# A change to a kernel

A Trainium2 kernel in Tile for eight cores. Each change is traced through the code before it is run; then its result is given, and at the end why.

## The inputs

From the reference program:

~~~python
kernel_name = 'mk_adj_preln_d2_adj_r2_bf4812'
~~~

The reference program's inputs, by name, type and shape, before any split over the cores:

~~~text
x: bfloat16 [8192, 128]
adj: bfloat16 [8192, 8192]
L0_gnn_h: bfloat16 [8192, 128]
L1_gnn_W_msg: bfloat16 [128, 128]
L1_gnn_b_msg: bfloat16 [128]
L1_gnn_W_ih: bfloat16 [384, 128]
L1_gnn_W_hh: bfloat16 [384, 128]
L1_gnn_b_ih: bfloat16 [384]
L1_gnn_b_hh: bfloat16 [384]
~~~

## The kernel

This version passes the check below.

~~~python
from concourse import mybir
import concourse.bass as bass
BF = mybir.dt.bfloat16
F32 = mybir.dt.float32
ACT = mybir.ActivationFunctionType
ALU = mybir.AluOpType
CORES = ("core_a", "core_b", "hbm")
def input_shard_spec():
    return {"adj": (CORES, None), "x": (CORES, None), "L0_gnn_h": (CORES, None)}
def kernel(tc, ins, outs):
    nc = tc.nc
    adj, x, h = ins["adj"], ins["x"], ins["L0_gnn_h"]
    out = outs[0]
    def rows(ap):
        return ap.rearrange("(p t) f -> p (t f)", t=8)
    adj_v = adj.rearrange("(m b e) (R q k) -> b R e q m k", m=128, b=4, e=2, R=8, q=4)
    out_v = out.rearrange("(R p b e) f -> b p R (e f)", R=8, p=128, b=4, e=2)
    with (
        tc.sbuf_pool(name="big", bufs=1) as big,
        tc.sbuf_pool(name="land", bufs=6) as land,
        tc.sbuf_pool(name="const", bufs=1) as cp,
        tc.sbuf_pool(name="work", bufs=2) as wp,
        tc.psum_pool(name="psl1", bufs=1) as psl1,
        tc.psum_pool(name="psl0", bufs=1) as psl0,
        tc.psum_pool(name="psg", bufs=2) as psg,
        tc.psum_pool(name="pst", bufs=1) as pst,
    ):
        T = [big.tile([128, 32, 256], F32, name=f"T{b}") for b in range(4)]
        H0 = [big.tile([128, 8, 512], BF, name=f"H0_{k}") for k in range(2)]
        H1 = [big.tile([128, 8, 256], BF, name=f"H1_{b}") for b in range(4)]
        Y = [H0[b // 2][:, :, (b % 2) * 256 : (b % 2) * 256 + 256] for b in range(4)]
        xo = cp.tile([128, 1024], BF, name="xo")
        nc.sync.dma_start(out=xo[:], in_=rows(x))
        ho = cp.tile([128, 1024], BF, name="ho")
        nc.scalar.dma_start(out=ho[:], in_=rows(h))
        eps = cp.tile([128, 1], F32, name="eps")
        nc.vector.memset(eps[:], 1e-5)
        def layernorm_relu(src, dst, n):
            st = wp.tile([128, n, 6], F32, name=f"st{n}")
            mv = wp.tile([128, n, 2], F32, name=f"mv{n}")
            for t in range(n):
                nc.vector.bn_stats(out=st[:, t, :], in_=src[:, t, :])
            for t in range(n):
                nc.vector.bn_aggr(out=mv[:, t, :], in_=st[:, t, :])
            sd = wp.tile([128, n], F32, name=f"sd{n}")
            nc.scalar.activation(sd[:], mv[:, :, 1], ACT.Sqrt, bias=eps[:])
            rs = wp.tile([128, n], F32, name=f"rs{n}")
            nc.vector.reciprocal(out=rs[:], in_=sd[:])
            nm = wp.tile([128, n], F32, name=f"nm{n}")
            nc.vector.scalar_tensor_tensor(
                out=nm[:], in0=mv[:, :, 0], scalar=-1.0, in1=rs[:], op0=ALU.mult, op1=ALU.mult
            )
            for t in range(n):
                nc.scalar.activation(
                    dst[:, t, :], src[:, t, :], ACT.Relu, bias=nm[:, t : t + 1], scale=rs[:, t : t + 1]
                )
        h0 = cp.tile([128, 8, 128], BF, name="h0")
        xo_t = xo[:].rearrange("p (t f) -> p t f", t=8)
        ho_t = ho[:].rearrange("p (t f) -> p t f", t=8)
        with tc.collective(
            replica_groups=[list(range(8))],
            shared_outs=[t[:] for t in H0 + H1],
            sems=10,
        ) as cc:
            def gather(k, dst, src):
                n = cc.remote_dma_broadcast_einops(dst, src, remote_sem=cc.sems[k], repeat="R p c -> S p R c")
                cc.wait_inc(cc.sems[k], n, acquire=[dst])
            for k in range(2):
                layernorm_relu(xo_t[:, 4 * k : 4 * k + 4, :], h0[:, 4 * k : 4 * k + 4, :], 4)
                gather(k, H0[k][:], h0[:, 4 * k : 4 * k + 4, :].rearrange("p t f -> p (t f)"))
            idf = cp.tile([128, 128], F32, name="idf")
            nc.gpsimd.memset(idf[:], 0.0)
            nc.gpsimd.affine_select(
                out=idf[:], in_=idf[:], compare_op=ALU.not_equal, fill=1.0, base=0,
                pattern=[[-1, 128]], channel_multiplier=1,
            )
            idb = cp.tile([128, 128], BF, name="idb")
            nc.vector.tensor_copy(out=idb[:], in_=idf[:])
            wn = cp.tile([128, 7, 128], BF, name="wn")
            nc.scalar.dma_start(out=wn[:, 0, :], in_=ins["L1_gnn_W_msg"][:, :])
            nc.scalar.dma_start(out=wn[:, 1:4, :], in_=ins["L1_gnn_W_ih"].rearrange("(t p) f -> p t f", p=128))
            nc.scalar.dma_start(out=wn[:, 4:7, :], in_=ins["L1_gnn_W_hh"].rearrange("(t p) f -> p t f", p=128))
            bmsg = cp.tile([128, 1], BF, name="bmsg")
            nc.scalar.dma_start(out=bmsg[:], in_=ins["L1_gnn_b_msg"].rearrange("(p o) -> p o", o=1))
            bmsgf = cp.tile([128, 1], F32, name="bmsgf")
            nc.vector.tensor_copy(out=bmsgf[:], in_=bmsg[:])
            bb = cp.tile([128, 512], BF, name="bb")
            nc.vector.memset(bb[:], 0.0)
            b_ih = ins["L1_gnn_b_ih"].rearrange("(o p) -> o p", o=1)
            b_hh = ins["L1_gnn_b_hh"].rearrange("(o p) -> o p", o=1)
            nc.scalar.dma_start(out=bb[0:1, 0:384], in_=b_ih)
            nc.scalar.dma_start(out=bb[1:2, 0:256], in_=b_hh[:, 0:256])
            nc.scalar.dma_start(out=bb[1:2, 384:512], in_=b_hh[:, 256:384])
            ones = cp.tile([128, 128], BF, name="ones")
            nc.vector.memset(ones[:], 0.0)
            nc.vector.memset(ones[0:2, :], 1.0)
            wt = cp.tile([128, 8, 128], BF, name="wt")
            nc.vector.memset(wt[:, 4, :], 0.0)
            for t in range(7):
                tp = pst.tile([128, 256], F32, name="tp")
                tpb = tp[:].bitcast(BF)[:, 0:128]
                nc.tensor.transpose(tpb, wn[:, t, :], idb[:])
                nc.vector.tensor_copy(out=wt[:, t if t < 4 else t + 1, :], in_=tpb)
            wihT = wt[:, 1:5, :].rearrange("p t f -> p (t f)")
            whhT = wt[:, 5:8, :].rearrange("p t f -> p (t f)")
            base = cp.tile([128, 8, 128], F32, name="base")
            nc.vector.scalar_tensor_tensor(
                out=base[:], in0=ho_t, scalar=0.1, in1=xo_t, op0=ALU.mult, op1=ALU.add
            )
            x1 = base
            h1 = cp.tile([128, 8, 128], BF, name="h1")
            h1T = cp.tile([128, 8, 128], BF, name="h1T")
            acc1 = [psl1.tile([128, 256], F32, name=f"acc1_{b}") for b in range(4)]
            def adjT(b, R, c, e):
                return T[b][:, 4 * R + c, :].bitcast(BF).rearrange("p (i e) -> p i e", e=2)[:, :, e]
            def load(b, R):
                for e in range(2):
                    A = land.tile([128, 4, 256], BF, name="A")
                    nc.sync.dma_start(out=A[:], in_=adj_v[b, R, e])
                    nc.vector.transpose(
                        out=T[b][:, 4 * R : 4 * R + 4, 128 * e : 128 * e + 128].rearrange("p c (r s) -> p s c r", s=4),
                        in_=A[:].rearrange("p s k -> p (s k)").bitcast(F32).rearrange("p (s r c) -> p s c r", s=4, c=4),
                    )
            def l0_mm(b, R, acc):
                for c in range(4):
                    for e in range(2):
                        t = 2 * c + e
                        nc.tensor.matmul(
                            acc[:], lhsT=H0[t // 4][:, R, (t % 4) * 128 : (t % 4) * 128 + 128], rhs=adjT(b, R, c, e),
                            start=(R == 0 and t == 0), stop=(R == 7 and t == 7),
                        )
            def l0_post(b, acc):
                agg = wp.tile([128, 256], F32, name="agg")
                nc.scalar.activation(agg[:], acc[:], ACT.Copy, scale=0.9)
                tp = pst.tile([128, 256], F32, name="tp")
                for e in range(2):
                    nc.tensor.transpose(tp[:, e * 128 : e * 128 + 128], agg[:, e * 128 : e * 128 + 128], idf[:])
                xb = x1[:, 2 * b : 2 * b + 2, :]
                nc.vector.tensor_add(
                    out=xb, in0=base[:, 2 * b : 2 * b + 2, :], in1=tp[:].rearrange("p (t f) -> p t f", t=2)
                )
                hb = h1[:, 2 * b : 2 * b + 2, :]
                layernorm_relu(xb, hb, 2)
                gather(2 + b, H1[b][:], hb.rearrange("p t f -> p (t f)"))
            def h1_transposes(b):
                tp = pst.tile([128, 256], F32, name="tp")
                tpb = tp[:].bitcast(BF)[:, 0:256]
                for e in range(2):
                    nc.tensor.transpose(tpb[:, e * 128 : e * 128 + 128], h1[:, 2 * b + e, :], idb[:])
                nc.scalar.copy(out=h1T[:, 2 * b : 2 * b + 2, :].rearrange("p t f -> p (t f)"), in_=tpb)
            seen = [0] * 4
            def l1_mm(c, b):
                for R in range(8):
                    for e in range(2):
                        nc.tensor.matmul(
                            acc1[b][:], lhsT=H1[c][:, R, e * 128 : e * 128 + 128], rhs=adjT(b, R, c, e),
                            start=(seen[b] == 0), stop=(seen[b] == 63),
                        )
                        seen[b] += 1
            def l1_post(b):
                aggb = wp.tile([128, 256], BF, name="aggb")
                nc.scalar.copy(out=aggb[:], in_=acc1[b][:])
                mp = pst.tile([128, 256], F32, name="tp")
                nc.tensor.matmul(mp[:], lhsT=wt[:, 0, :], rhs=aggb[:], start=True, stop=True)
                msg = wp.tile([128, 256], BF, name="msg")
                nc.scalar.activation(msg[:], mp[:], ACT.Relu, bias=bmsgf[:])
                yb = wp.tile([128, 2, 128], BF, name="yb")
                for e in range(2):
                    t = 2 * b + e
                    g = psg.tile([128, 512], F32, name="g")
                    m = msg[:, e * 128 : e * 128 + 128]
                    hT = h1T[:, t, :]
                    nc.tensor.matmul(g[:], lhsT=ones[:], rhs=bb[:], start=True, stop=False)
                    nc.tensor.matmul(g[:, 0:256], lhsT=hT, rhs=whhT[:, 0:256], start=False, stop=False, skip_group_check=True)
                    nc.tensor.matmul(g[:, 384:512], lhsT=hT, rhs=whhT[:, 256:384], start=False, stop=False, skip_group_check=True)
                    nc.tensor.matmul(g[:], lhsT=m, rhs=wihT, start=False, stop=True)
                    rz = wp.tile([128, 256], F32, name="rz")
                    nc.scalar.activation(rz[:], g[:, 0:256], ACT.Sigmoid)
                    n1 = wp.tile([128, 128], F32, name="n1")
                    nc.vector.tensor_mul(out=n1[:], in0=rz[:, 0:128], in1=g[:, 384:512])
                    n2 = wp.tile([128, 128], F32, name="n2")
                    nc.vector.tensor_add(out=n2[:], in0=n1[:], in1=g[:, 256:384])
                    nn = wp.tile([128, 128], F32, name="nn")
                    nc.scalar.activation(nn[:], n2[:], ACT.Tanh)
                    zc = wp.tile([128, 128], F32, name="zc")
                    nc.gpsimd.tensor_scalar(out=zc[:], in0=rz[:, 128:256], scalar1=-1.0, scalar2=1.0, op0=ALU.mult, op1=ALU.add)
                    w1 = wp.tile([128, 128], F32, name="w1")
                    nc.gpsimd.tensor_mul(out=w1[:], in0=rz[:, 128:256], in1=h1[:, t, :])
                    w2 = wp.tile([128, 128], F32, name="w2")
                    nc.gpsimd.tensor_add(out=w2[:], in0=w1[:], in1=x1[:, t, :])
                    p1 = wp.tile([128, 128], F32, name="p1")
                    nc.vector.tensor_mul(out=p1[:], in0=nn[:], in1=zc[:])
                    nc.vector.tensor_add(out=yb[:, e, :], in0=p1[:], in1=w2[:])
                gather(6 + b, Y[b], yb[:].rearrange("p t f -> p (t f)"))
                nc.sync.dma_start(out=out_v[b], in_=Y[b])
            ahead = [(b, R) for b in range(4) for R in range(8)]
            def load_next(n):
                for _ in range(n):
                    if ahead:
                        load(*ahead.pop(0))
            load_next(3)
            with tc.manual_schedule(engines={mybir.EngineType.PE}):
                post = None
                fill = {2: [(0, 0), (0, 1)], 3: [(1, 0), (1, 1), (0, 2)]}
                for b in range(4):
                    acc = psl0.tile([128, 256], F32, name="acc0")
                    todo = list(fill.get(b, []))
                    for R in range(8):
                        load_next(1 if R < 7 else 0)
                        l0_mm(b, R, acc)
                        if R == 4 and b > 0:
                            h1_transposes(b - 1)
                        if R % 3 == 2 and todo:
                            l1_mm(*todo.pop(0))
                    for td in todo:
                        l1_mm(*td)
                    l0_post(b, acc)
                    load_next(1)
                done = [c for v in fill.values() for c in v]
                first = [(c, b) for c in range(3) for b in range(4) if (c, b) not in done]
                for i, cb in enumerate(first):
                    l1_mm(*cb)
                    if i == 2:
                        h1_transposes(3)
                for b in range(4):
                    l1_mm(3, b)
                    if b > 0:
                        l1_post(b - 1)
                l1_post(3)
~~~

## The check

Each version is built for the chip and then run in the instruction-level simulator with its race detector on. The run must end, and the outputs must be finite and agree with the reference within bounds. A version can fail by a data race, a semaphore race, a deadlock, NaN or inf, wrong values, a read of memory that it has not written, or a refusal by the build. The simulator fills memory that was never written with NaN and refuses most reads of bytes that still belong to an earlier tile. Tile gives a tile its slot at its first write; tiles of one tag take their slots in the order in which the code first writes them, while other ready work may be reordered; a deadlock over slots is found when the kernel is built.

## Change 1, to the kernel above

~~~diff
--- before.py
+++ after.py
@@ -4,6 +4,7 @@
 F32 = mybir.dt.float32
 ACT = mybir.ActivationFunctionType
 ALU = mybir.AluOpType
+ENG = mybir.EngineType
 CORES = ("core_a", "core_b", "hbm")
 def input_shard_spec():
     return {"adj": (CORES, None), "x": (CORES, None), "L0_gnn_h": (CORES, None)}
@@ -17,100 +18,108 @@
     out_v = out.rearrange("(R p b e) f -> b p R (e f)", R=8, p=128, b=4, e=2)
     with (
         tc.sbuf_pool(name="big", bufs=1) as big,
-        tc.sbuf_pool(name="land", bufs=6) as land,
+        tc.sbuf_pool(name="land", bufs=5) as land,
         tc.sbuf_pool(name="const", bufs=1) as cp,
         tc.sbuf_pool(name="work", bufs=2) as wp,
         tc.psum_pool(name="psl1", bufs=1) as psl1,
-        tc.psum_pool(name="psl0", bufs=1) as psl0,
+        tc.psum_pool(name="psl0", bufs=2) as psl0,
         tc.psum_pool(name="psg", bufs=2) as psg,
-        tc.psum_pool(name="pst", bufs=1) as pst,
+        tc.psum_pool(name="pst", bufs=2) as pst,
     ):
         T = [big.tile([128, 32, 256], F32, name=f"T{b}") for b in range(4)]
         H0 = [big.tile([128, 8, 512], BF, name=f"H0_{k}") for k in range(2)]
         H1 = [big.tile([128, 8, 256], BF, name=f"H1_{b}") for b in range(4)]
         Y = [H0[b // 2][:, :, (b % 2) * 256 : (b % 2) * 256 + 256] for b in range(4)]
-        xo = cp.tile([128, 1024], BF, name="xo")
-        nc.sync.dma_start(out=xo[:], in_=rows(x))
-        ho = cp.tile([128, 1024], BF, name="ho")
-        nc.scalar.dma_start(out=ho[:], in_=rows(h))
-        eps = cp.tile([128, 1], F32, name="eps")
-        nc.vector.memset(eps[:], 1e-5)
-        def layernorm_relu(src, dst, n):
+        xo = cp.tile([128, 8, 128], BF, name="xo")
+        nc.sync.dma_start(out=xo[:].rearrange("p t f -> p (t f)"), in_=rows(x))
+        ho = cp.tile([128, 8, 128], BF, name="ho")
+        eps = cp.tile([128, 4], F32, name="eps")
+        mhalf = cp.tile([128, 4], F32, name="mhalf")
+        warm = cp.tile([128, 1], F32, name="warm")
+        nc.gpsimd.memset(mhalf[:], -0.5)
+        def rstd_of(mv, n):
+            rs = wp.tile([128, n], F32, name=f"rs{n}")
+            nc.gpsimd.tensor_scalar_add(out=rs[:], in0=mv[:, :, 1], scalar1=1e-5)
+            rp = wp.tile([128, n], F32, name=f"rp{n}")
+            nc.gpsimd.tensor_tensor(out=rp[:], in0=rs[:], in1=mhalf[:, 0:n], op=ALU.pow)
+            nm = wp.tile([128, n], F32, name=f"nm{n}")
+            nc.gpsimd.tensor_mul(out=nm[:], in0=mv[:, :, 0], in1=rp[:])
+            nn = wp.tile([128, n], F32, name=f"nn{n}")
+            nc.gpsimd.tensor_scalar_mul(out=nn[:], in0=nm[:], scalar1=-1.0)
+            return rp, nn
+        def stats(src, n):
             st = wp.tile([128, n, 6], F32, name=f"st{n}")
             mv = wp.tile([128, n, 2], F32, name=f"mv{n}")
             for t in range(n):
                 nc.vector.bn_stats(out=st[:, t, :], in_=src[:, t, :])
             for t in range(n):
                 nc.vector.bn_aggr(out=mv[:, t, :], in_=st[:, t, :])
-            sd = wp.tile([128, n], F32, name=f"sd{n}")
-            nc.scalar.activation(sd[:], mv[:, :, 1], ACT.Sqrt, bias=eps[:])
-            rs = wp.tile([128, n], F32, name=f"rs{n}")
-            nc.vector.reciprocal(out=rs[:], in_=sd[:])
-            nm = wp.tile([128, n], F32, name=f"nm{n}")
-            nc.vector.scalar_tensor_tensor(
-                out=nm[:], in0=mv[:, :, 0], scalar=-1.0, in1=rs[:], op0=ALU.mult, op1=ALU.mult
-            )
-            for t in range(n):
-                nc.scalar.activation(
-                    dst[:, t, :], src[:, t, :], ACT.Relu, bias=nm[:, t : t + 1], scale=rs[:, t : t + 1]
-                )
+            return mv
         h0 = cp.tile([128, 8, 128], BF, name="h0")
-        xo_t = xo[:].rearrange("p (t f) -> p t f", t=8)
-        ho_t = ho[:].rearrange("p (t f) -> p t f", t=8)
-        with tc.collective(
-            replica_groups=[list(range(8))],
-            shared_outs=[t[:] for t in H0 + H1],
-            sems=10,
-        ) as cc:
+        with (
+            tc.collective(
+                replica_groups=[list(range(8))], shared_outs=[t[:] for t in H0 + H1], sems=10
+            ) as cc,
+            tc.manual_schedule(engines={ENG.PE, ENG.DVE, ENG.Activation, ENG.Pool}),
+        ):
             def gather(k, dst, src):
                 n = cc.remote_dma_broadcast_einops(dst, src, remote_sem=cc.sems[k], repeat="R p c -> S p R c")
                 cc.wait_inc(cc.sems[k], n, acquire=[dst])
+            nc.vector.memset(warm[:], 0.0)
+            nc.scalar.activation(warm[:], warm[:], ACT.Sigmoid)
+            mvs = [stats(xo[:, 4 * k : 4 * k + 4, :], 4) for k in range(2)]
             for k in range(2):
-                layernorm_relu(xo_t[:, 4 * k : 4 * k + 4, :], h0[:, 4 * k : 4 * k + 4, :], 4)
-                gather(k, H0[k][:], h0[:, 4 * k : 4 * k + 4, :].rearrange("p t f -> p (t f)"))
+                rp, nn = rstd_of(mvs[k], 4)
+                hk = h0[:, 4 * k : 4 * k + 4, :]
+                for t in range(4):
+                    nc.vector.tensor_scalar(
+                        out=hk[:, t, :], in0=xo[:, 4 * k + t, :], scalar1=rp[:, t : t + 1], scalar2=nn[:, t : t + 1],
+                        op0=ALU.mult, op1=ALU.add,
+                    )
+                nc.vector.tensor_scalar_max(out=hk, in0=hk, scalar1=0.0)
+                gather(k, H0[k][:], hk.rearrange("p t f -> p (t f)"))
+            wn = cp.tile([128, 7, 128], BF, name="wn")
+            bmsg = cp.tile([128, 1], BF, name="bmsg")
+            bmsgf = cp.tile([128, 1], F32, name="bmsgf")
+            bb = cp.tile([128, 512], BF, name="bb")
+            ones = cp.tile([128, 128], BF, name="ones")
+            wt = cp.tile([128, 8, 128], BF, name="wt")
             idf = cp.tile([128, 128], F32, name="idf")
+            idb = cp.tile([128, 128], BF, name="idb")
             nc.gpsimd.memset(idf[:], 0.0)
             nc.gpsimd.affine_select(
                 out=idf[:], in_=idf[:], compare_op=ALU.not_equal, fill=1.0, base=0,
                 pattern=[[-1, 128]], channel_multiplier=1,
             )
-            idb = cp.tile([128, 128], BF, name="idb")
-            nc.vector.tensor_copy(out=idb[:], in_=idf[:])
-            wn = cp.tile([128, 7, 128], BF, name="wn")
-            nc.scalar.dma_start(out=wn[:, 0, :], in_=ins["L1_gnn_W_msg"][:, :])
-            nc.scalar.dma_start(out=wn[:, 1:4, :], in_=ins["L1_gnn_W_ih"].rearrange("(t p) f -> p t f", p=128))
-            nc.scalar.dma_start(out=wn[:, 4:7, :], in_=ins["L1_gnn_W_hh"].rearrange("(t p) f -> p t f", p=128))
-            bmsg = cp.tile([128, 1], BF, name="bmsg")
-            nc.scalar.dma_start(out=bmsg[:], in_=ins["L1_gnn_b_msg"].rearrange("(p o) -> p o", o=1))
-            bmsgf = cp.tile([128, 1], F32, name="bmsgf")
-            nc.vector.tensor_copy(out=bmsgf[:], in_=bmsg[:])
-            bb = cp.tile([128, 512], BF, name="bb")
-            nc.vector.memset(bb[:], 0.0)
+            nc.gpsimd.memset(bb[:], 0.0)
+            nc.gpsimd.memset(ones[:], 0.0)
+            nc.gpsimd.memset(ones[0:2, :], 1.0)
+            nc.gpsimd.memset(wt[:, 4, :], 0.0)
+            nc.gpsimd.dma_start(out=ho[:].rearrange("p t f -> p (t f)"), in_=rows(h))
+            nc.gpsimd.dma_start(out=wn[:, 0, :], in_=ins["L1_gnn_W_msg"][:, :])
+            nc.gpsimd.dma_start(out=wn[:, 1:4, :], in_=ins["L1_gnn_W_ih"].rearrange("(t p) f -> p t f", p=128))
+            nc.gpsimd.dma_start(out=wn[:, 4:7, :], in_=ins["L1_gnn_W_hh"].rearrange("(t p) f -> p t f", p=128))
+            nc.gpsimd.dma_start(out=bmsg[:], in_=ins["L1_gnn_b_msg"].rearrange("(p o) -> p o", o=1))
             b_ih = ins["L1_gnn_b_ih"].rearrange("(o p) -> o p", o=1)
             b_hh = ins["L1_gnn_b_hh"].rearrange("(o p) -> o p", o=1)
-            nc.scalar.dma_start(out=bb[0:1, 0:384], in_=b_ih)
-            nc.scalar.dma_start(out=bb[1:2, 0:256], in_=b_hh[:, 0:256])
-            nc.scalar.dma_start(out=bb[1:2, 384:512], in_=b_hh[:, 256:384])
-            ones = cp.tile([128, 128], BF, name="ones")
-            nc.vector.memset(ones[:], 0.0)
-            nc.vector.memset(ones[0:2, :], 1.0)
-            wt = cp.tile([128, 8, 128], BF, name="wt")
-            nc.vector.memset(wt[:, 4, :], 0.0)
-            for t in range(7):
-                tp = pst.tile([128, 256], F32, name="tp")
-                tpb = tp[:].bitcast(BF)[:, 0:128]
-                nc.tensor.transpose(tpb, wn[:, t, :], idb[:])
-                nc.vector.tensor_copy(out=wt[:, t if t < 4 else t + 1, :], in_=tpb)
+            nc.gpsimd.dma_start(out=bb[0:1, 0:384], in_=b_ih)
+            nc.gpsimd.dma_start(out=bb[1:2, 0:256], in_=b_hh[:, 0:256])
+            nc.gpsimd.dma_start(out=bb[1:2, 384:512], in_=b_hh[:, 256:384])
             wihT = wt[:, 1:5, :].rearrange("p t f -> p (t f)")
             whhT = wt[:, 5:8, :].rearrange("p t f -> p (t f)")
+            def weight_transposes():
+                for t in range(7):
+                    tp = pst.tile([128, 256], F32, name="tp")
+                    tpb = tp[:].bitcast(BF)[:, 0:128]
+                    nc.tensor.transpose(tpb, wn[:, t, :], idb[:])
+                    nc.scalar.copy(out=wt[:, t if t < 4 else t + 1, :], in_=tpb)
+                nc.scalar.copy(out=bmsgf[:], in_=bmsg[:])
             base = cp.tile([128, 8, 128], F32, name="base")
-            nc.vector.scalar_tensor_tensor(
-                out=base[:], in0=ho_t, scalar=0.1, in1=xo_t, op0=ALU.mult, op1=ALU.add
-            )
             x1 = base
             h1 = cp.tile([128, 8, 128], BF, name="h1")
             h1T = cp.tile([128, 8, 128], BF, name="h1T")
-            acc1 = [psl1.tile([128, 256], F32, name=f"acc1_{b}") for b in range(4)]
+            acc1t = [psl1.tile([128, 512], F32, name=f"acc1_{b}") for b in range(2)]
+            acc1 = [acc1t[b % 2][:, (b // 2) * 256 : (b // 2) * 256 + 256] for b in range(4)]
             def adjT(b, R, c, e):
                 return T[b][:, 4 * R + c, :].bitcast(BF).rearrange("p (i e) -> p i e", e=2)[:, :, e]
             def load(b, R):
@@ -122,16 +131,16 @@
                         in_=A[:].rearrange("p s k -> p (s k)").bitcast(F32).rearrange("p (s r c) -> p s c r", s=4, c=4),
                     )
             def l0_mm(b, R, acc):
-                for c in range(4):
-                    for e in range(2):
-                        t = 2 * c + e
-                        nc.tensor.matmul(
-                            acc[:], lhsT=H0[t // 4][:, R, (t % 4) * 128 : (t % 4) * 128 + 128], rhs=adjT(b, R, c, e),
-                            start=(R == 0 and t == 0), stop=(R == 7 and t == 7),
-                        )
-            def l0_post(b, acc):
+                for t in range(8):
+                    nc.tensor.matmul(
+                        acc[:], lhsT=H0[t // 4][:, R, (t % 4) * 128 : (t % 4) * 128 + 128], rhs=adjT(b, R, t // 2, t % 2),
+                        start=(R == 0 and t == 0), stop=(R == 7 and t == 7),
+                    )
+            def post_copy(b, acc):
                 agg = wp.tile([128, 256], F32, name="agg")
                 nc.scalar.activation(agg[:], acc[:], ACT.Copy, scale=0.9)
+                return agg
+            def post_rest(b, agg):
                 tp = pst.tile([128, 256], F32, name="tp")
                 for e in range(2):
                     nc.tensor.transpose(tp[:, e * 128 : e * 128 + 128], agg[:, e * 128 : e * 128 + 128], idf[:])
@@ -140,7 +149,9 @@
                     out=xb, in0=base[:, 2 * b : 2 * b + 2, :], in1=tp[:].rearrange("p (t f) -> p t f", t=2)
                 )
                 hb = h1[:, 2 * b : 2 * b + 2, :]
-                layernorm_relu(xb, hb, 2)
+                rp, nn = rstd_of(stats(xb, 2), 2)
+                for t in range(2):
+                    nc.scalar.activation(hb[:, t, :], xb[:, t, :], ACT.Relu, bias=nn[:, t : t + 1], scale=rp[:, t : t + 1])
                 gather(2 + b, H1[b][:], hb.rearrange("p t f -> p (t f)"))
             def h1_transposes(b):
                 tp = pst.tile([128, 256], F32, name="tp")
@@ -153,77 +164,113 @@
                 for R in range(8):
                     for e in range(2):
                         nc.tensor.matmul(
-                            acc1[b][:], lhsT=H1[c][:, R, e * 128 : e * 128 + 128], rhs=adjT(b, R, c, e),
-                            start=(seen[b] == 0), stop=(seen[b] == 63),
+                            acc1[b], lhsT=H1[c][:, R, e * 128 : e * 128 + 128], rhs=adjT(b, R, c, e),
+                            start=(seen[b] == 0 and b < 2), stop=(seen[b] == 63), skip_group_check=True,
                         )
                         seen[b] += 1
-            def l1_post(b):
+            def gru_pre(b):
+                gs = []
+                for e in range(2):
+                    g = psg.tile([128, 512], F32, name="g")
+                    hT = h1T[:, 2 * b + e, :]
+                    nc.tensor.matmul(g[:], lhsT=ones[:], rhs=bb[:], start=True, stop=False)
+                    nc.tensor.matmul(g[:, 0:256], lhsT=hT, rhs=whhT[:, 0:256], start=False, stop=False, skip_group_check=True)
+                    nc.tensor.matmul(g[:, 384:512], lhsT=hT, rhs=whhT[:, 256:384], start=False, stop=False, skip_group_check=True)
+                    gs.append(g)
+                return gs
+            def l1_agg(b):
                 aggb = wp.tile([128, 256], BF, name="aggb")
-                nc.scalar.copy(out=aggb[:], in_=acc1[b][:])
+                nc.scalar.copy(out=aggb[:], in_=acc1[b])
+                return aggb
+            def l1_msg(b, aggb):
                 mp = pst.tile([128, 256], F32, name="tp")
                 nc.tensor.matmul(mp[:], lhsT=wt[:, 0, :], rhs=aggb[:], start=True, stop=True)
                 msg = wp.tile([128, 256], BF, name="msg")
                 nc.scalar.activation(msg[:], mp[:], ACT.Relu, bias=bmsgf[:])
+                return msg
+            def l1_gates(b, gs, msg):
+                for e in range(2):
+                    nc.tensor.matmul(gs[e][:], lhsT=msg[:, e * 128 : e * 128 + 128], rhs=wihT, start=False, stop=True)
                 yb = wp.tile([128, 2, 128], BF, name="yb")
+                rz, zc, w2, n2, nn, p1 = [
+                    [wp.tile([128, w], F32, name=f"{nm}{e}") for e in range(2)]
+                    for nm, w in (("rz", 256), ("zc", 128), ("w2", 128), ("n2", 128), ("nn", 128), ("p1", 128))
+                ]
+                for e in range(2):
+                    nc.scalar.activation(rz[e][:], gs[e][:, 0:256], ACT.Sigmoid)
+                    nc.vector.tensor_mul(out=n2[e][:], in0=rz[e][:, 0:128], in1=gs[e][:, 384:512])
+                    nc.vector.tensor_add(out=n2[e][:], in0=n2[e][:], in1=gs[e][:, 256:384])
+                for e in range(2):
+                    nc.scalar.activation(nn[e][:], n2[e][:], ACT.Tanh)
                 for e in range(2):
                     t = 2 * b + e
-                    g = psg.tile([128, 512], F32, name="g")
-                    m = msg[:, e * 128 : e * 128 + 128]
-                    hT = h1T[:, t, :]
-                    nc.tensor.matmul(g[:], lhsT=ones[:], rhs=bb[:], start=True, stop=False)
-                    nc.tensor.matmul(g[:, 0:256], lhsT=hT, rhs=whhT[:, 0:256], start=False, stop=False, skip_group_check=True)
-                    nc.tensor.matmul(g[:, 384:512], lhsT=hT, rhs=whhT[:, 256:384], start=False, stop=False, skip_group_check=True)
-                    nc.tensor.matmul(g[:], lhsT=m, rhs=wihT, start=False, stop=True)
-                    rz = wp.tile([128, 256], F32, name="rz")
-                    nc.scalar.activation(rz[:], g[:, 0:256], ACT.Sigmoid)
-                    n1 = wp.tile([128, 128], F32, name="n1")
-                    nc.vector.tensor_mul(out=n1[:], in0=rz[:, 0:128], in1=g[:, 384:512])
-                    n2 = wp.tile([128, 128], F32, name="n2")
-                    nc.vector.tensor_add(out=n2[:], in0=n1[:], in1=g[:, 256:384])
-                    nn = wp.tile([128, 128], F32, name="nn")
-                    nc.scalar.activation(nn[:], n2[:], ACT.Tanh)
-                    zc = wp.tile([128, 128], F32, name="zc")
-                    nc.gpsimd.tensor_scalar(out=zc[:], in0=rz[:, 128:256], scalar1=-1.0, scalar2=1.0, op0=ALU.mult, op1=ALU.add)
-                    w1 = wp.tile([128, 128], F32, name="w1")
-                    nc.gpsimd.tensor_mul(out=w1[:], in0=rz[:, 128:256], in1=h1[:, t, :])
-                    w2 = wp.tile([128, 128], F32, name="w2")
-                    nc.gpsimd.tensor_add(out=w2[:], in0=w1[:], in1=x1[:, t, :])
-                    p1 = wp.tile([128, 128], F32, name="p1")
-                    nc.vector.tensor_mul(out=p1[:], in0=nn[:], in1=zc[:])
-                    nc.vector.tensor_add(out=yb[:, e, :], in0=p1[:], in1=w2[:])
+                    nc.vector.tensor_scalar(out=zc[e][:], in0=rz[e][:, 128:256], scalar1=-1.0, scalar2=1.0, op0=ALU.mult, op1=ALU.add)
+                    nc.vector.tensor_mul(out=w2[e][:], in0=rz[e][:, 128:256], in1=h1[:, t, :])
+                    nc.vector.tensor_add(out=w2[e][:], in0=w2[e][:], in1=x1[:, t, :])
+                for e in range(2):
+                    nc.vector.tensor_mul(out=p1[e][:], in0=nn[e][:], in1=zc[e][:])
+                    nc.vector.tensor_add(out=yb[:, e, :], in0=p1[e][:], in1=w2[e][:])
                 gather(6 + b, Y[b], yb[:].rearrange("p t f -> p (t f)"))
                 nc.sync.dma_start(out=out_v[b], in_=Y[b])
             ahead = [(b, R) for b in range(4) for R in range(8)]
-            def load_next(n):
+            def load_next(n=1):
                 for _ in range(n):
                     if ahead:
                         load(*ahead.pop(0))
-            load_next(3)
-            with tc.manual_schedule(engines={mybir.EngineType.PE}):
-                post = None
-                fill = {2: [(0, 0), (0, 1)], 3: [(1, 0), (1, 1), (0, 2)]}
-                for b in range(4):
+            fill = {17: [(0, 0)], 20: [(0, 1)], 25: [(1, 0)], 28: [(1, 1)]}
+            done = [c for v in fill.values() for c in v]
+            load_next(4)
+            nc.vector.tensor_copy(out=idb[:], in_=idf[:])
+            load_next(4)
+            nc.vector.scalar_tensor_tensor(out=base[:], in0=ho[:], scalar=0.1, in1=xo[:], op0=ALU.mult, op1=ALU.add)
+            agg = None
+            for k in range(32):
+                b, R = divmod(k, 8)
+                if R == 0:
                     acc = psl0.tile([128, 256], F32, name="acc0")
-                    todo = list(fill.get(b, []))
-                    for R in range(8):
-                        load_next(1 if R < 7 else 0)
-                        l0_mm(b, R, acc)
-                        if R == 4 and b > 0:
-                            h1_transposes(b - 1)
-                        if R % 3 == 2 and todo:
-                            l1_mm(*todo.pop(0))
-                    for td in todo:
-                        l1_mm(*td)
-                    l0_post(b, acc)
-                    load_next(1)
-                done = [c for v in fill.values() for c in v]
-                first = [(c, b) for c in range(3) for b in range(4) if (c, b) not in done]
-                for i, cb in enumerate(first):
+                lead = {0: 10, 1: 9}.get(b, 9)
+                while ahead and 32 - len(ahead) < min(32, k + (3 if b == 0 else 2)):
+                    load_next()
+                l0_mm(b, R, acc)
+                if b > 0 and R == 0:
+                    post_rest(b - 1, agg)
+                if b == 1 and R == 2:
+                    weight_transposes()
+                if b > 0 and R == 4:
+                    h1_transposes(b - 1)
+                for cb in fill.get(k, []):
                     l1_mm(*cb)
-                    if i == 2:
-                        h1_transposes(3)
-                for b in range(4):
-                    l1_mm(3, b)
-                    if b > 0:
-                        l1_post(b - 1)
-                l1_post(3)
+                if R == 7:
+                    agg = post_copy(b, acc)
+            todo = [(c, b) for b in range(4) for c in range(3) if (c, b) not in done]
+            l1_mm(*todo.pop(0))
+            post_rest(3, agg)
+            early = [cb for cb in todo if cb[0] < 2]
+            for cb in early[:3]:
+                l1_mm(*cb)
+                todo.remove(cb)
+            h1_transposes(3)
+            pend = None
+            for b in range(4):
+                for cb in [cb for cb in todo if cb[1] == b]:
+                    l1_mm(*cb)
+                    if pend:
+                        l1_gates(*pend)
+                        pend = None
+                if b == 0:
+                    for cb in [cb for cb in todo if cb[1] == 3][:2]:
+                        l1_mm(*cb)
+                        todo.remove(cb)
+                gs = gru_pre(b)
+                l1_mm(3, b)
+                if pend:
+                    l1_gates(*pend)
+                aggb = l1_agg(b)
+                if b < 3:
+                    nxt = [cb for cb in todo if cb[1] == b + 1]
+                    if nxt:
+                        l1_mm(*nxt[0])
+                        todo.remove(nxt[0])
+                msg = l1_msg(b, aggb)
+                pend = (b, gs, msg)
+            l1_gates(*pend)
~~~

### Trace

1. The hunks, in order.
 - `ENG` alias. `land` goes 6 to 5 slots, `psl0` and `pst` 1 to 2 banks each.
 - `xo`, `ho` become 3-D tiles. `eps` is widened and no longer written. `mhalf` and `warm` are added.
 - LayerNorm is split into `stats` (DVE) and `rstd_of` (Pool, `ALU.pow`).
 - The manual schedule now covers PE, DVE, Activation and Pool, from the first gather on.
 - Constants and weight loads move to Pool. Weight transposes move into the loop at `b == 1 and R == 2`.
 - `acc1` becomes two banks holding two halves each, with `start` only for `b < 2`.
 - `l0_post` is split into `post_copy` and `post_rest`.
 - `l1_post` is split into `gru_pre`, `l1_agg`, `l1_msg`, `l1_gates`. The `g` tiles (tag `g`, `psg` with 2 slots) now live across these calls.
 - The main loop is flattened to `k` in 0..31, and the tail uses `todo` and `pend`.

2. PSUM space. `psl1` takes 2 banks, `psl0` 2, `psg` 2 and `pst` 2, a total of 8 of 8. It fits exactly.

3. SBUF bytes per partition.
 - `big`: T 4 × 32768, H0 2 × 8192, H1 4 × 4096, total 163840.
 - `land`: 5 × 2048 = 10240.
 - `const`: 20224 for the large tiles plus about 160 for five small ones, 20384.
 - `work`, per slot: agg 1024, aggb, msg and yb 1536, rz0 and rz1 2048, ten 512-byte tiles 5120, small ones about 480. That is 10208, twice 20416.
 - The sum is 214880. The Trainium skill's SBUF page gives approximately 208 KiB usable, 212992, after the descriptor scratch. The sum is about 1.9 KB above. The old version by the same count is 211616, which fits. This is a serious suspicion, but the page's figure is approximate and the exact allocator limit is not printed. It stays open.

4. Operands of `rstd_of`. `mv`, `rs`, `mhalf`, `rp` are all SBUF, so Pool touches no PSUM. `mhalf` is written by `nc.gpsimd.memset(mhalf[:], -0.5)` before its first read. The Trainium skill does not say whether Pool accepts `pow`; nothing printed refuses it. `eps` has no reader left, so its missing write harms nothing. `warm` is written before its activation.

5. Shared `acc1` banks. Bank 0 holds b=0 and b=2, bank 1 holds b=1 and b=3. Does a later group lose its sum? The first matmuls are `(0,0)` at k=17 and `(0,1)` at k=20, with start. Groups 2 and 3 begin only in the tail, with `start` false. The PSUM page says first_mm clears the bits of the whole bank and a clear bit means overwrite; the halves use disjoint columns. PE keeps code order, so the sums are right. `l1_agg` reading one half while PE writes the other is within one tile, and the bank tracker serializes it.

6. Loads. Eight loads precede k=0. At k=6 the test is 8 < 9, so one load follows; at k=7, 9 < 10, one more; from k=8 the target is k+2. `l0_mm` at k needs k+1 loads, always met. At k=30 the target is 32 and nothing is left after. Each `A` is freed by its own DVE transpose, so five slots only limit depth.

7. Does the ordered DVE or Activation stream close a cycle in the main loop? At k=8, `post_rest(0)` needs `agg` from `post_copy` at k=7, emitted earlier. Its DVE add follows the PE transposes, Pool follows DVE, and the Relu follows Pool. `weight_transposes` writes seven `tp` tiles over two slots, each released by an Activation copy just after its transpose. None of these waits points forward.

8. The tail's lists by hand. `done` is (0,0), (0,1), (1,0), (1,1). `todo` starts as (2,0), (2,1), (0,2), (1,2), (2,2), (0,3), (1,3), (2,3). `todo.pop(0)` issues (2,0). `early` is (0,2), (1,2), (0,3), (1,3); its first three are issued and removed. Left: (2,1), (2,2), (1,3), (2,3).

9. Trip b=0. No pair has b=0 and `pend` is None. The `b == 0` branch issues (1,3) and (2,3) and removes them. `gs = gru_pre(0)` first-writes two `g` tiles, filling both slots of `psg`. `l1_mm(3, 0)` brings `seen[0]` to 64. Then `nxt = [(2,1)]`, which is issued and removed. `pend = (0, gs, msg)`.

10. Trip b=1. `todo` is now [(2,2)]. The loop `for cb in [cb for cb in todo if cb[1] == b]` is empty, and the flush `if pend: l1_gates(*pend)` sits inside that loop. Is `pend` flushed anywhere else before new `g` tiles? The next executed line is `gs = gru_pre(b)`, which first-writes a third `g` with `nc.tensor.matmul(g[:], lhsT=ones[:], ...)`. Only after `l1_mm(3, b)` comes `if pend: l1_gates(*pend)`.

11. Slots of `g` at that point. Both belong to b=0's tiles. Their remaining accessors are in `l1_gates(0)`: the PE matmul `nc.tensor.matmul(gs[e][:], ..., rhs=wihT, start=False, stop=True)`, then the Sigmoid and two DVE reads. A release depends on all accessors. PE is under `tc.manual_schedule`, so its order is code order: the third `g`'s first matmul stands before the matmul that must run for a slot to be freed. PE waits on itself, on every schedule.

12. Remaining trips, briefly. At b=1 `nxt` issues (2,2), so b=2 finds an empty list too, and the same cycle would recur there and at b=3. `pst` holds only short-lived `tp` tiles, so it adds nothing.

13. Ranking. The `g` slot cycle follows entirely from printed lines and depends on no schedule; a slot deadlock is found when the kernel is built. The SBUF sum of step 3 could bring a refusal for space instead, but rests on an approximate limit. The forecast is a deadlock at `gru_pre(1)`, with a space refusal as the main alternative.

Verdict before the run: it deadlocks (chance of passing: 3 in 100).

### Result

The version was refused by the build.

~~~text
ValueError: Not enough space for pool "work" with 19.9375 kb per partition, max_allocated=0 in MemoryType.SB. There was 17.9375 kb per partition left
Pool allocated at kernel.py:34
~~~

## Trying a fix

Step 3 found it: its 20416 bytes for `work` are the message's 19.9375 kb, and 17.9375 kb were left, so 2 kb must go. Steps 10 and 11 found the `g` slot deadlock behind it: `l1_gates(*pend)` must precede the next `gru_pre(b)`.

~~~diff
--- before.py
+++ after.py
@@ -34,5 +34,4 @@
         nc.sync.dma_start(out=xo[:].rearrange("p t f -> p (t f)"), in_=rows(x))
         ho = cp.tile([128, 8, 128], BF, name="ho")
-        eps = cp.tile([128, 4], F32, name="eps")
         mhalf = cp.tile([128, 4], F32, name="mhalf")
         warm = cp.tile([128, 1], F32, name="warm")
@@ -193,7 +192,7 @@
                     nc.tensor.matmul(gs[e][:], lhsT=msg[:, e * 128 : e * 128 + 128], rhs=wihT, start=False, stop=True)
                 yb = wp.tile([128, 2, 128], BF, name="yb")
-                rz, zc, w2, n2, nn, p1 = [
+                rz, zc, w2, n2 = [
                     [wp.tile([128, w], F32, name=f"{nm}{e}") for e in range(2)]
-                    for nm, w in (("rz", 256), ("zc", 128), ("w2", 128), ("n2", 128), ("nn", 128), ("p1", 128))
+                    for nm, w in (("rz", 256), ("zc", 128), ("w2", 128), ("n2", 128))
                 ]
                 for e in range(2):
@@ -202,5 +201,5 @@
                     nc.vector.tensor_add(out=n2[e][:], in0=n2[e][:], in1=gs[e][:, 256:384])
                 for e in range(2):
-                    nc.scalar.activation(nn[e][:], n2[e][:], ACT.Tanh)
+                    nc.scalar.activation(n2[e][:], n2[e][:], ACT.Tanh)
                 for e in range(2):
                     t = 2 * b + e
@@ -209,6 +208,6 @@
                     nc.vector.tensor_add(out=w2[e][:], in0=w2[e][:], in1=x1[:, t, :])
                 for e in range(2):
-                    nc.vector.tensor_mul(out=p1[e][:], in0=nn[e][:], in1=zc[e][:])
-                    nc.vector.tensor_add(out=yb[:, e, :], in0=p1[e][:], in1=w2[e][:])
+                    nc.vector.tensor_mul(out=n2[e][:], in0=n2[e][:], in1=zc[e][:])
+                    nc.vector.tensor_add(out=yb[:, e, :], in0=n2[e][:], in1=w2[e][:])
                 gather(6 + b, Y[b], yb[:].rearrange("p t f -> p (t f)"))
                 nc.sync.dma_start(out=out_v[b], in_=Y[b])
@@ -262,8 +261,8 @@
                         l1_mm(*cb)
                         todo.remove(cb)
-                gs = gru_pre(b)
                 l1_mm(3, b)
                 if pend:
                     l1_gates(*pend)
+                gs = gru_pre(b)
                 aggb = l1_agg(b)
                 if b < 3:
~~~

Dropping `nn{e}` and `p1{e}` frees four 512-byte tiles in each of two slots, 4 kb, against 2 kb missing; Tanh and the product go in place in `n2`. Every `gru_pre(b)` now follows the gates of `b - 1`, so at most two `g` tiles live, and their readers wait for no later PE work. `acc1` keeps its order. The remaining risk is a fault that the build refusal hid, such as `ALU.pow` on Pool or its accuracy. Chance of passing: 80 in 100.

The patched version passed the check.

The run confirms that the patched version builds and passes the check; it was not run on a chip. It cures the space shortfall and removes the `g` slot cycle, though no run tested either part alone. Given up: `gru_pre(b)` no longer stands ahead of `l1_mm(3, b)` on PE, and the separate `nn` and `p1` results of `l1_gates`. Dropping the unused `eps` was not needed, as 4 kb were freed without it.

## Why change 1 failed

All SBUF pools open at the same time must fit together in one partition's free bytes: the message shows that rule, and the Trainium skill's SBUF page gives the approximate limit. Before the change one `rz` and seven 512-byte gate tags per slot kept the sum below it. For `g`, a slot is released only after all accessors of its tile; the old `l1_post` emitted them all before another pass wrote a new `g`.

On a chip. The build refuses this version, so no program exists and nothing reaches a chip.

The trace in hindsight. Step 13 went wrong, not the count. Step 3 had the right `work` figure but left the matter open because "the page's figure is approximate". Its sum was 1888 bytes above the stated limit, which pointed to refusal; the old kernel's 211616 lay under that limit, so the fact that it fits did not speak against it. Step 13 ranked the slot cycle first, assuming that the build would get that far; space for the pools was refused first.

Steps 9 to 11 still hold on the printed code, but that deadlock was not run here. The patched version does not have it: `if pend: l1_gates(*pend)` now stands before `gs = gru_pre(b)`. Step 1 has one small slip on which nothing later rests: the manual schedule opens before the `warm` memset and the first `stats`, not at the first gather.

To carry over. When a change adds or widens tags or slots in any SBUF pool, add up all SBUF pools open at the same time in bytes per partition, each tag times its `bufs` and small tiles padded. Where the sum is above the stated usable SBUF, expect a refusal for space, and rank it ahead of a deadlock over slots.
